# A change to a kernel

A Trainium2 kernel in Tile for eight cores. Each change is traced through the code before it is run; then its result is given, and at the end why.

## The inputs

From the reference program:

~~~python
kernel_name = 'mk_seq_preln_d1_jaxref_r8_9fd931'
~~~

The reference program's inputs, by name, type and shape, before any split over the cores:

~~~text
L0_attn_x: bfloat16 [16, 256, 128]
L0_attn_W_kv: bfloat16 [128, 32]
L0_attn_g_kv: bfloat16 [32]
L0_attn_W_kdec: bfloat16 [32, 128]
L0_attn_W_vdec: bfloat16 [32, 128]
L0_attn_W_q: bfloat16 [128, 64]
L0_attn_W_qdec: bfloat16 [64, 128]
L0_attn_W_krope: bfloat16 [128, 512]
L0_attn_W_qrope: bfloat16 [64, 512]
L0_attn_W_o: bfloat16 [128, 128]
L0_ffn_phi_w: bfloat16 [2048, 128]
L0_ffn_phi_b: bfloat16 [2048]
L0_ffn_expert_w: bfloat16 [64, 128, 128]
L0_ffn_expert_b: bfloat16 [64, 128]
~~~

## The kernel

This version passes the check below.

~~~python
from contextlib import ExitStack
import numpy as np
import ml_dtypes
import concourse.bass as bass
from concourse import mybir
AF = mybir.ActivationFunctionType
ALU = mybir.AluOpType
AX = mybir.AxisListType
F32 = mybir.dt.float32
BF = mybir.dt.bfloat16
def input_shard_spec():
    return {}
def _rope_np():
    inv = 1.0 / 10000.0 ** (np.arange(0, 32, 2, dtype=np.float32) / 32)
    fr = np.outer(np.arange(256, dtype=np.float32), inv)
    emb = np.concatenate([fr, fr], -1)
    return np.cos(emb).astype(np.float32), np.sin(emb).astype(np.float32)
def slow_path(tc, nc, ins, outs):
    x2 = ins["L0_attn_x"].rearrange("b t d -> (b t) d")
    o2 = outs[0].rearrange("b t d -> (b t) d")
    cos, sin = _rope_np()
    mask = np.zeros((128, 2, 256), np.float32)
    for qt in range(2):
        q = np.arange(128)[:, None] + 128 * qt
        mask[:, qt, :] = np.where(np.arange(256)[None, :] <= q, 0.0, -1e30)
    d_id = nc.inline_tensor(np.eye(128, dtype=np.float32).astype(ml_dtypes.bfloat16), name="slow_id")
    d_cs = nc.inline_tensor(np.stack([cos.T, sin.T], 1).copy(), name="slow_cs")
    d_mask = nc.inline_tensor(mask, name="slow_mask")
    x1d = nc.dram_tensor("slow_x1", [4096, 128], F32)
    with tc.sbuf_pool(name="slow_c", bufs=1) as cp, tc.sbuf_pool(name="slow_w", bufs=1) as wp, \
            tc.psum_pool(name="slow_p", bufs=2) as pp:
        dma = nc.sync.dma_start
        ident = cp.tile([128, 128], BF, name="s_ident")
        dma(out=ident[:], in_=d_id[:])
        cs = cp.tile([32, 2, 256], F32, name="s_cs")
        dma(out=cs[:], in_=d_cs[:])
        mk = cp.tile([128, 2, 256], F32, name="s_mk")
        dma(out=mk[:], in_=d_mask[:])
        W = {}
        for k, shp in (("W_kv", [128, 32]), ("W_q", [128, 64]), ("W_kdec", [32, 128]), ("W_vdec", [32, 128]),
                       ("W_qdec", [64, 128]), ("W_krope", [128, 512]), ("W_qrope", [64, 512]), ("W_o", [128, 128])):
            W[k] = cp.tile(shp, BF, name="s_" + k)
            dma(out=W[k][:], in_=ins["L0_attn_" + k][:, :])
        g = cp.tile([128, 32], BF, name="s_g")
        dma(out=g[:], in_=ins["L0_attn_g_kv"][:].unsqueeze(0).to_broadcast([128, 32]))
        for k, rows in (("W_krope", 128), ("W_qrope", 64)):
            r = cp.tile([rows, 16, 2, 16], BF, name="s_rot" + k)
            v = W[k][:].rearrange("p (h a b) -> p h a b", h=16, a=2)
            nc.vector.tensor_scalar(out=r[:, :, 0, :], in0=v[:, :, 1, :], scalar1=-1.0, scalar2=None, op0=ALU.mult)
            nc.vector.tensor_copy(out=r[:, :, 1, :], in_=v[:, :, 0, :])
            W["rot" + k] = r
        eps5 = cp.tile([128, 1], F32, name="s_eps5")
        nc.vector.memset(eps5[:], 1e-5)
        eps6 = cp.tile([128, 1], F32, name="s_eps6")
        nc.vector.memset(eps6[:], 1e-6)
        def rstd_of(var, eps, shape, tag):
            t = wp.tile(shape, F32, name="s_rs" + tag)
            nc.scalar.activation(out=t[:], in_=var, func=AF.Ln, bias=eps[:])
            nc.scalar.activation(out=t[:], in_=t[:], func=AF.Exp, scale=-0.5)
            return t
        def norm(src, dst, tag, clip=False):
            st = wp.tile([128, 6], F32, name="s_st" + tag)
            mv = wp.tile([128, 2], F32, name="s_mv" + tag)
            nc.vector.bn_stats(out=st[:], in_=src)
            nc.vector.bn_aggr(out=mv[:], in_=st[:])
            rs = rstd_of(mv[:, 1:2], eps5, [128, 1], tag)
            nc.vector.tensor_scalar(out=dst, in0=src, scalar1=mv[:, 0:1], scalar2=rs[:], op0=ALU.subtract, op1=ALU.mult)
        def tp(dst, src, rows=128, cols=128):
            ps = pp.tile([128, 128], BF, name="s_tp")
            nc.tensor.transpose(ps[:cols, :rows], src, ident[:rows, :rows])
            nc.vector.tensor_copy(out=dst, in_=ps[:cols, :rows])
        sc = 1.0 / np.sqrt(np.float32(40.0))
        with tc.For_i(0, 16, 1) as b:
            xs = wp.tile([128, 2, 128], BF, name="s_x")
            dma(out=xs[:], in_=x2[bass.ds(b * 256, 256), :].rearrange("(t p) d -> p t d", p=128))
            xn = wp.tile([128, 2, 128], BF, name="s_xn")
            xnT = wp.tile([128, 256], BF, name="s_xnT")
            for t in range(2):
                norm(xs[:, t, :], xn[:, t, :], "a")
                tp(xnT[:, t * 128:(t + 1) * 128], xn[:, t, :])
            kvn = wp.tile([128, 2, 32], BF, name="s_kvn")
            kvT = wp.tile([32, 256], BF, name="s_kvT")
            vv = wp.tile([128, 2, 128], BF, name="s_v")
            for t in range(2):
                ps = pp.tile([128, 512], F32, name="s_mm")
                nc.tensor.matmul(ps[:, :32], lhsT=xnT[:, t * 128:(t + 1) * 128], rhs=W["W_kv"][:], start=True, stop=True)
                sq = wp.tile([128, 32], F32, name="s_sq")
                ss = wp.tile([128, 1], F32, name="s_ss")
                kc = wp.tile([128, 32], F32, name="s_kc")
                nc.vector.tensor_copy(out=kc[:], in_=ps[:, :32])
                nc.vector.tensor_tensor(out=sq[:], in0=kc[:], in1=kc[:], op=ALU.mult)
                nc.vector.tensor_reduce(out=ss[:], in_=sq[:], axis=AX.X, op=ALU.add)
                nc.vector.tensor_scalar(out=ss[:], in0=ss[:], scalar1=1.0 / 32, scalar2=None, op0=ALU.mult)
                rs = rstd_of(ss[:], eps6, [128, 1], "kv")
                nc.vector.scalar_tensor_tensor(out=kvn[:, t, :], in0=kc[:], scalar=rs[:], in1=g[:], op0=ALU.mult, op1=ALU.mult)
                tp(kvT[:, t * 128:(t + 1) * 128], kvn[:, t, :], 128, 32)
                ps2 = pp.tile([128, 512], F32, name="s_mm")
                nc.tensor.matmul(ps2[:, :128], lhsT=kvT[:, t * 128:(t + 1) * 128], rhs=W["W_vdec"][:], start=True, stop=True)
                nc.vector.tensor_copy(out=vv[:, t, :], in_=ps2[:, :128])
            qcT = wp.tile([64, 256], BF, name="s_qcT")
            ps = pp.tile([128, 512], F32, name="s_mm")
            nc.tensor.matmul(ps[:64, :256], lhsT=W["W_q"][:], rhs=xnT[:], start=True, stop=True)
            nc.vector.tensor_copy(out=qcT[:], in_=ps[:64, :256])
            ao = wp.tile([128, 2, 128], BF, name="s_ao")
            for h in range(16):
                hr = slice(32 * h, 32 * h + 32)
                hc = slice(8 * h, 8 * h + 8)
                rr = []
                for nm, src, wk, wc in (("q", qcT, "W_qrope", "W_qdec"), ("k", xnT, "W_krope", "W_kdec")):
                    ps = pp.tile([128, 512], F32, name="s_mm")
                    nc.tensor.matmul(ps[:32, :256], lhsT=W[wk][:, hr], rhs=src[:], start=True, stop=True)
                    nc.tensor.matmul(ps[:32, 256:], lhsT=W["rot" + wk][:, h].rearrange("p a b -> p (a b)"), rhs=src[:], start=True, stop=True)
                    t1 = wp.tile([32, 256], F32, name="s_t1")
                    t2 = wp.tile([32, 256], F32, name="s_t2")
                    ro = wp.tile([32, 256], BF, name="s_ro" + nm)
                    nc.vector.tensor_tensor(out=t1[:], in0=ps[:32, :256], in1=cs[:, 0, :], op=ALU.mult)
                    nc.vector.tensor_tensor(out=t2[:], in0=ps[:32, 256:], in1=cs[:, 1, :], op=ALU.mult)
                    nc.vector.tensor_tensor(out=ro[:], in0=t1[:], in1=t2[:], op=ALU.add)
                    ps2 = pp.tile([128, 512], F32, name="s_mm")
                    nc.tensor.matmul(ps2[:8, :256], lhsT=W[wc][:, hc], rhs=(src if nm == "q" else kvT)[:], start=True, stop=True)
                    co = wp.tile([8, 256], BF, name="s_co" + nm)
                    nc.vector.tensor_copy(out=co[:], in_=ps2[:8, :256])
                    rr.append((ro, co))
                (qr, qc), (kr, kc) = rr
                P = wp.tile([128, 2, 256], BF, name="s_P")
                l = wp.tile([128, 2], F32, name="s_l")
                for qt in range(2):
                    qs = slice(qt * 128, qt * 128 + 128)
                    ps = pp.tile([128, 512], F32, name="s_mm")
                    nc.tensor.matmul(ps[:, :256], lhsT=qr[:, qs], rhs=kr[:], start=True, stop=False)
                    nc.tensor.matmul(ps[:, :256], lhsT=qc[:, qs], rhs=kc[:], start=False, stop=True)
                    sm = wp.tile([128, 256], F32, name="s_sm")
                    mx = wp.tile([128, 1], F32, name="s_mx")
                    nc.vector.tensor_tensor(out=sm[:], in0=ps[:, :256], in1=mk[:, qt, :], op=ALU.add)
                    nc.vector.tensor_reduce(out=mx[:], in_=sm[:], axis=AX.X, op=ALU.max)
                    nc.vector.tensor_scalar(out=mx[:], in0=mx[:], scalar1=-float(sc), scalar2=None, op0=ALU.mult)
                    nc.scalar.activation(out=P[:, qt, :], in_=sm[:], func=AF.Exp, bias=mx[:], scale=float(sc), accum_out=l[:, qt:qt + 1])
                nc.vector.reciprocal(out=l[:], in_=l[:])
                PT = wp.tile([128, 2, 256], BF, name="s_PT")
                for qt in range(2):
                    for kt in range(2):
                        tp(PT[:, kt, qt * 128:(qt + 1) * 128], P[:, qt, kt * 128:(kt + 1) * 128])
                for qt in range(2):
                    ps = pp.tile([128, 512], F32, name="s_mm")
                    for kt in range(2):
                        nc.tensor.matmul(ps[:, :8], lhsT=PT[:, kt, qt * 128:(qt + 1) * 128], rhs=vv[:, kt, hc], start=kt == 0, stop=kt == 1)
                    nc.vector.tensor_scalar(out=ao[:, qt, hc], in0=ps[:, :8], scalar1=l[:, qt:qt + 1], scalar2=None, op0=ALU.mult)
            for t in range(2):
                aoT = wp.tile([128, 128], BF, name="s_aoT")
                tp(aoT[:], ao[:, t, :])
                ps = pp.tile([128, 512], F32, name="s_mm")
                nc.tensor.matmul(ps[:, :128], lhsT=aoT[:], rhs=W["W_o"][:], start=True, stop=True)
                x1 = wp.tile([128, 128], F32, name="s_x1")
                nc.vector.tensor_tensor(out=x1[:], in0=ps[:, :128], in1=xs[:, t, :], op=ALU.add)
                dma(out=x1d[bass.ds(b * 256 + t * 128, 128), :], in_=x1[:])
        phiT = cp.tile([128, 2048], BF, name="s_phiT")
        for j in range(16):
            ph = wp.tile([128, 128], BF, name="s_ph")
            dma(out=ph[:], in_=ins["L0_ffn_phi_w"][j * 128:(j + 1) * 128, :])
            tp(phiT[:, j * 128:(j + 1) * 128], ph[:])
        brow = cp.tile([1, 2048], BF, name="s_brow")
        dma(out=brow[:], in_=ins["L0_ffn_phi_b"][:].unsqueeze(0))
        ones = cp.tile([1, 128], BF, name="s_ones")
        nc.vector.memset(ones[:], 1.0)
        acc = cp.tile([128, 16, 128], F32, name="s_acc")
        nc.vector.memset(acc[:], 0.0)
        Yt = cp.tile([128, 16, 128], BF, name="s_Yt")
        def logits(i, by_slot):
            x1 = wp.tile([128, 128], F32, name="f_x1")
            dma(out=x1[:], in_=x1d[bass.ds(i * 128, 128), :])
            xn = wp.tile([128, 128], BF, name="f_xn")
            norm(x1[:], xn[:], "f")
            xT = wp.tile([128, 128], BF, name="f_xT")
            tp(xT[:], xn[:])
            L = wp.tile([128, 2048], F32, name="f_L")
            for c in range(4):
                ps = pp.tile([128, 512], F32, name="s_mm")
                nc.tensor.matmul(ps[:], lhsT=xT[:], rhs=phiT[:, c * 512:(c + 1) * 512], start=True, stop=False)
                nc.tensor.matmul(ps[:], lhsT=ones[:], rhs=brow[:, c * 512:(c + 1) * 512], start=False, stop=True)
                nc.vector.tensor_copy(out=L[:, c * 512:(c + 1) * 512], in_=ps[:])
            if by_slot:
                view = lambda t: t[:].rearrange("p (n s) -> p s n", n=64)
                G, N = 32, 64
            else:
                view = lambda t: t[:].rearrange("p (n s) -> p n s", n=64)
                G, N = 64, 32
            m = wp.tile([128, G], F32, name="f_m")
            nc.vector.tensor_reduce(out=m[:], in_=view(L), axis=AX.X, op=ALU.max)
            nc.vector.tensor_tensor(out=view(L), in0=view(L), in1=m[:].unsqueeze(2).to_broadcast([128, G, N]), op=ALU.subtract)
            nc.scalar.activation(out=L[:], in_=L[:], func=AF.Exp)
            nc.vector.tensor_reduce(out=m[:], in_=view(L), axis=AX.X, op=ALU.add)
            nc.vector.reciprocal(out=m[:], in_=m[:])
            D = wp.tile([128, 2048], BF, name="f_D")
            nc.vector.tensor_tensor(out=view(D), in0=view(L), in1=m[:].unsqueeze(2).to_broadcast([128, G, N]), op=ALU.mult)
            return x1, xn, D
        with tc.For_i(0, 32, 1) as i:
            _, xn, D = logits(i, False)
            for c in range(4):
                ps = pp.tile([128, 512], F32, name="s_mm")
                for k in range(4):
                    j = 4 * c + k
                    nc.tensor.matmul(ps[:, k * 128:(k + 1) * 128], lhsT=D[:, j * 128:(j + 1) * 128], rhs=xn[:], start=True, stop=True)
                a = acc[:, 4 * c:4 * c + 4, :].rearrange("p a b -> p (a b)")
                nc.vector.tensor_tensor(out=a, in0=a, in1=ps[:], op=ALU.add)
        for j in range(16):
            a = acc[:, j, :]
            nc.vector.tensor_scalar(out=a, in0=a, scalar1=-33000.0, scalar2=65000.0, op0=ALU.max, op1=ALU.min)
            z = wp.tile([128, 128], F32, name="m_z")
            norm(a, z[:], "m")
            zt = wp.tile([128, 128], BF, name="m_zt")
            nc.scalar.activation(out=zt[:], in_=z[:], func=AF.Tanh)
            zT = wp.tile([128, 128], BF, name="m_zT")
            tp(zT[:], zt[:])
            we = wp.tile([128, 4, 128], BF, name="m_we")
            dma(out=we[:], in_=ins["L0_ffn_expert_w"][4 * j:4 * j + 4].rearrange("n d h -> d n h"))
            bb = wp.tile([128, 128], BF, name="m_bb")
            for k in range(4):
                dma(out=bb[32 * k:32 * k + 32, :], in_=ins["L0_ffn_expert_b"][4 * j + k:4 * j + k + 1, :].to_broadcast([32, 128]))
            ps = pp.tile([128, 512], F32, name="s_mm")
            for k in range(4):
                nc.tensor.matmul(ps[32 * k:32 * k + 32, :128], lhsT=zT[:, 32 * k:32 * k + 32], rhs=we[:, k, :], start=True, stop=True, tile_position=(0, 32 * k))
            nc.vector.tensor_tensor(out=Yt[:, j, :], in0=ps[:, :128], in1=bb[:], op=ALU.add)
        with tc.For_i(0, 32, 1) as i:
            x1, _, C = logits(i, True)
            CT = wp.tile([128, 16, 128], BF, name="f_CT")
            for j in range(16):
                tp(CT[:, j, :], C[:, j * 128:(j + 1) * 128])
            ps = pp.tile([128, 512], F32, name="s_mm")
            for j in range(16):
                nc.tensor.matmul(ps[:, :128], lhsT=CT[:, j, :], rhs=Yt[:, j, :], start=j == 0, stop=j == 15)
            ob = wp.tile([128, 128], BF, name="f_o")
            nc.vector.tensor_tensor(out=ob[:], in0=ps[:, :128], in1=x1[:], op=ALU.add)
            dma(out=o2[bass.ds(i * 128, 128), :], in_=ob[:])
from concourse.libnrt import PhysicalAddress
from concourse.kernels.custom_comms.operand import get_peer_info
PE, ACT, DVE, POOL, SP = (mybir.EngineType.PE, mybir.EngineType.Activation, mybir.EngineType.DVE,
                          mybir.EngineType.Pool, mybir.EngineType.SP)
GROUPS = [list(range(8))]
HEAT = 3
def _consts():
    P = np.arange(128)
    cos, sin = _rope_np()
    ident = np.eye(128, dtype=np.float32)
    sel_c = (P[:, None] // 8 == P[None, :] // 8).astype(np.float32)
    ones = np.full((128, 128), 1.0 / 128, np.float32)
    sel_r = (P[:, None] // 8 == np.arange(16)[None, :]).astype(np.float32)
    one = np.ones((128, 32), np.float32)
    cent = (ident - ones).astype(np.float32)
    pack = np.concatenate([ident, cos.T[P % 32], sin.T[P % 32], cent, sel_c, ones, sel_r, one], 1)
    return pack.astype(ml_dtypes.bfloat16), None
def fast_path(tc, nc, ins, outs):
    x2 = ins["L0_attn_x"].rearrange("b t d -> (b t) d")
    o2 = outs[0].rearrange("b t d -> (b t) d")
    pack, _ = _consts()
    d_pack = nc.inline_tensor(pack, name="c_pack")
    SC = float(1.0 / np.sqrt(np.float32(40.0)))
    with ExitStack() as st:
        cp = st.enter_context(tc.sbuf_pool(name="cp", bufs=1))
        wp = st.enter_context(tc.sbuf_pool(name="wp", bufs=3))
        pa = st.enter_context(tc.psum_pool(name="pa", bufs=2))
        po = st.enter_context(tc.psum_pool(name="po", bufs=1))
        pb = st.enter_context(tc.psum_pool(name="pb", bufs=1))
        pr = st.enter_context(tc.psum_pool(name="pr", bufs=2))
        def A():
            return pa.tile([128, 2, 512], F32, name="A")
        def R(dt=F32):
            return pr.tile([128, 512 if dt == F32 else 1024], dt, name="R")
        def B(dt=F32):
            return pb.tile([128, 512 if dt == F32 else 1024], dt, name="B")
        def O():
            return po.tile([128, 512], F32, name="O")
        pid = nc.sync.partition_id()
        nc.scalar.preload_act_table_set("natural_log_exp_and_others")
        xa = cp.tile([128, 2, 2, 128], BF, name="xa")
        nc.sync.dma_start(out=xa[:], in_=x2[bass.ds(pid * 512, 512), :].rearrange("(b p t) d -> p b t d", b=2, t=2))
        ct = cp.tile([128, pack.shape[1]], BF, name="ct")
        nc.scalar.dma_start(out=ct[:, 0:640], in_=d_pack[:, 0:640])
        ident = ct[:, 0:128]
        cst = ct[:, 128:640].rearrange("p (a t) -> p a t", a=2)
        cent, selC, onesm, selR, one = ct[:, 640:768], ct[:, 768:896], ct[:, 896:1024], ct[:, 1024:1040], ct[:, 1040:1072]
        W = {}
        def loadw(k, shp, eng):
            W[k] = cp.tile(shp, BF, name="w_" + k)
            eng.dma_start(out=W[k][:], in_=ins["L0_attn_" + k][:, :])
        loadw("W_krope", [128, 512], nc.gpsimd)
        W["W_qrope"] = cp.tile([128, 512], BF, name="w_qrope")
        nc.gpsimd.memset(W["W_qrope"][64:128, :], 0.0)
        nc.scalar.dma_start(out=W["W_qrope"][0:64, :], in_=ins["L0_attn_W_qrope"][:, :])
        W["W_q"] = cp.tile([128, 128], BF, name="w_q")
        for k in range(2):
            nc.sync.dma_start(out=W["W_q"][:, 64 * k:64 * k + 64], in_=ins["L0_attn_W_q"][:, :])
        loadw("W_kv", [128, 32], nc.gpsimd)
        loadw("W_kdec", [32, 128], nc.sync)
        loadw("W_qdec", [64, 128], nc.gpsimd)
        gcol = cp.tile([32, 1], BF, name="gcol")
        nc.sync.dma_start(out=gcol[:], in_=ins["L0_attn_g_kv"][:].unsqueeze(1))
        loadw("W_vdec", [32, 128], nc.sync)
        nc.sync.dma_start(out=ct[:, 640:], in_=d_pack[:, 640:])
        phiR = cp.tile([128, 1, 2048], BF, name="phiR")
        phin = cp.tile([128, 16, 128], BF, name="phin")
        nc.sync.dma_start(out=phin[:], in_=ins["L0_ffn_phi_w"].rearrange("(c p) d -> p c d", c=16))
        brow = cp.tile([1, 2048], BF, name="brow")
        nc.sync.dma_start(out=brow[:], in_=ins["L0_ffn_phi_b"][:].unsqueeze(0))
        loadw("W_o", [128, 128], nc.sync)
        we = cp.tile([128, 8, 128], BF, name="we")
        nc.sync.dma_start(out=we[:], in_=ins["L0_ffn_expert_w"][bass.ds(pid * 8, 8)].rearrange("n d h -> d n h"))
        be = cp.tile([1, 1024], BF, name="be")
        nc.sync.dma_start(out=be[:], in_=ins["L0_ffn_expert_b"].rearrange("n h -> (n h)")[bass.ds(pid * 1024, 1024)].unsqueeze(0))
        warm = cp.tile([128, 512], BF, name="warm")
        nc.vector.memset(warm[:], 0.0)
        hb = [None]
        def heat(n, dep=None):
            for _ in range(n):
                r = warm[:] if dep is None else dep
                nc.tensor.matmul(hb[0][:, 0:r.shape[-1]], lhsT=warm[0:r.shape[0], 0:128], rhs=r, start=True, stop=True)
        eps5 = cp.tile([128, 1], F32, name="eps5")
        nc.vector.memset(eps5[:], 1e-5)
        one1 = cp.tile([128, 1], F32, name="one1")
        nc.vector.memset(one1[:], 1.0)
        zero = cp.tile([1, 512], BF, name="zero")
        nc.vector.memset(zero[:], 0.0)
        eps6 = cp.tile([128, 1], F32, name="eps6")
        nc.vector.memset(eps6[:], 1e-6)
        oa = [cp.tile([128, 7, 256 + 2 * b], BF, name="oa%d" % b) for b in range(2)]
        for o in oa:
            nc.vector.memset(o[:], 0.0)
        kpad = cp.tile([32, 4, 4, 4, 8], BF, name="kpad")
        nc.vector.memset(kpad[:], 0.0)
        lns = cp.tile([128, 1600], F32, name="lns")
        def rstd_of(out, var, eps, scale=1.0):
            nc.scalar.activation(out=out, in_=var, func=AF.Ln, bias=eps, scale=scale)
            nc.scalar.activation(out=out, in_=out, func=AF.Exp, scale=-0.5)
        def stats(n, src, tag):
            mv = wp.tile([128, n, 2], F32, name="mv" + tag)
            for t in range(n):
                s6 = wp.tile([128, 6], F32, name="s6" + tag, bufs=4)
                nc.vector.bn_stats(out=s6[:], in_=src(t))
                nc.vector.bn_aggr(out=mv[:, t, :], in_=s6[:])
            rs = wp.tile([128, n], F32, name="rs" + tag)
            rstd_of(rs[:], mv[:, :, 1], eps5[:])
            return rs, mv
        def normalise(n, src, dst, rs, mv):
            for t in range(n):
                nc.vector.tensor_scalar(out=dst(t), in0=src(t), scalar1=mv[:, t, 0:1], scalar2=rs[:, t:t + 1],
                                        op0=ALU.subtract, op1=ALU.mult)
        x1 = cp.tile([128, 2, 2, 128], F32, name="x1")
        xn2 = cp.tile([128, 2, 2, 128], BF, name="xn2")
        xn2T = cp.tile([128, 2, 256], BF, name="xn2T")
        xn = cp.tile([128, 4, 128], BF, name="xn")
        xnT = cp.tile([128, 512], BF, name="xnT")
        qcT = cp.tile([128, 512], BF, name="qcT")
        kvT = cp.tile([32, 512], BF, name="kvT")
        va = [cp.tile([128, 2, 16, 9], BF, name="va%d" % b) for b in range(2)]
        kcm = [cp.tile([128, 4, 256], BF, name="kcm%d" % b) for b in range(2)]
        qc = [cp.tile([128, 256], BF, name="qc%d" % b) for b in range(2)]
        phiT = cp.tile([128, 16, 16, 8], BF, name="phiT")
        phf = phiT[:].rearrange("d q p r -> d (q p r)")
        Dh = [[cp.tile([128, 1024], BF, name="D%d%d" % (h, i)) for i in range(4)] for h in range(2)]
        CT = cp.tile([128, 16, 512], BF, name="CT")
        rcv = [cp.tile([128, 8, 128], BF, name="rcv%d" % h) for h in range(2)]
        snd = [cp.tile([128, 8, 128], BF, name="snd%d" % h) for h in range(2)]
        qd = cp.tile([128, 4, 4, 8], BF, name="permq")
        nc.gpsimd.memset(qd[64:128], 0.0)
        qdf = qd[:].rearrange("p j v c -> p (j v c)")
        gf = cp.tile([32, 1], F32, name="gf")
        def rot(k, rows, eng):
            r = cp.tile([rows, 16, 2, 16], BF, name="rot" + k)
            v = W[k][:].rearrange("p (h a b) -> p h a b", h=16, a=2)
            eng.tensor_scalar(out=r[:, :, 0, :], in0=v[:, :, 1, :], scalar1=-1.0, scalar2=None, op0=ALU.mult)
            eng.tensor_copy(out=r[:, :, 1, :], in_=v[:, :, 0, :])
            W["r" + k] = r[:].rearrange("p h a b -> p (h a b)")
        def phi_tp(c):
            tps = B(BF)
            for k in range(4):
                nc.tensor.transpose(tps[:, k * 128:(k + 1) * 128], phin[:, 4 * c + k, :], ident)
            nc.scalar.copy(out=phiR[:, 0, 512 * c:512 * c + 512], in_=tps[:, 0:512])
        def phi_prep(c):
            ps = R()
            sl = slice(512 * c, 512 * c + 512)
            nc.tensor.matmul(ps[:], lhsT=cent, rhs=phiR[:, 0, sl], start=True, stop=False)
            nc.tensor.matmul(ps[:], lhsT=onesm[0:1, :], rhs=brow[:, sl], start=False, stop=True)
            o = phiT[:, :, :, 2 * c:2 * c + 2].rearrange("d q p r -> d r q p")
            i_ = ps[:].rearrange("d (r q p) -> d r q p", r=2, q=16)
            (nc.vector.tensor_copy if c % 2 else nc.scalar.copy)(out=o, in_=i_)
        rope_t, pend = {}, []
        def flush():
            while pend:
                eng, d, tm = pend.pop()
                eng.tensor_tensor(out=d[:], in0=tm[:, 0, :], in1=tm[:, 1, :], op=ALU.add)
        def half(n):
            b, v, isq = n // 8, (n % 8) // 2, n % 2
            src, wk = (qcT, "W_qrope") if isq else (xnT, "W_krope")
            ps = R()[:].rearrange("p (a t) -> p a t", a=2)
            r = src[:, b * 256:b * 256 + 256]
            nc.tensor.matmul(ps[:, 0, :], lhsT=W[wk][:, v * 128:(v + 1) * 128], rhs=r, start=True, stop=True)
            nc.tensor.matmul(ps[:, 1, :], lhsT=W["r" + wk][:, v * 128:(v + 1) * 128], rhs=r, start=True, stop=True)
            tm = wp.tile([128, 2, 256], BF, name="ropet", bufs=4)
            nc.vector.tensor_tensor(out=tm[:], in0=ps, in1=cst, op=ALU.mult)
            flush()
            d = cp.tile([128, 256], BF, name="rope%d" % n)
            rope_t[n] = d
            if not isq and n > 4:
                nc.gpsimd.tensor_tensor(out=d[:], in0=tm[:, 0, :], in1=tm[:, 1, :], op=ALU.add)
            else:
                pend.append((nc.vector, d, tm))
        kpf = kpad[:].rearrange("p u j v c -> p u (j v c)")
        def content_k(b, c):
            ps = B()
            for v in range(2):
                nc.tensor.matmul(ps[:, v * 256:v * 256 + 256], lhsT=kpf[:, 2 * c + v, :], rhs=kvT[:, b * 256:b * 256 + 256], start=True, stop=True)
            nc.scalar.copy(out=kcm[b][:, 2 * c:2 * c + 2].rearrange("p v t -> p (v t)"), in_=ps[:])
        def content_qv(b):
            ps = B()
            nc.tensor.matmul(ps[:, 0:256], lhsT=qdf, rhs=qcT[:, b * 256:b * 256 + 256], start=True, stop=True)
            for t in range(2):
                nc.tensor.matmul(ps[:, 256 + t * 128:384 + t * 128], lhsT=kvT[:, b * 256 + t * 128:b * 256 + t * 128 + 128], rhs=W["W_vdec"][:], start=True, stop=True)
            nc.scalar.copy(out=qc[b][:], in_=ps[:, 0:256])
            nc.scalar.copy(out=va[b][:, :, :, 0:8], in_=ps[:, 256:512].rearrange("p (t h c) -> p t h c", t=2, h=16))
        pts, o4s = {}, {}
        def scores(v):
            b, u = v // 4, v % 4
            kr, qr = rope_t[2 * v], rope_t[2 * v + 1]
            tls = [A(), A()]
            for _ in range(HEAT):
                nc.tensor.matmul(tls[0][:, 0, 0:256], lhsT=warm[:, 0:128], rhs=warm[:, 0:256], start=True, stop=True)
            for ks, qs, os_ in ((slice(0, 128), slice(0, 256), slice(0, 256)), (slice(128, 256), slice(128, 256), slice(256, 384))):
                for part, src_k, src_q in ((0, kr, qr), (1, kcm[b][:, u], qc[b])):
                    for j in range(4):
                        rr = slice(32 * j, 32 * j + 32)
                        nc.tensor.matmul(tls[j // 2][:, j % 2, os_], lhsT=src_k[rr, ks], rhs=src_q[rr, qs], start=part == 0,
                                         stop=part == 1, tile_position=(32 * j, 0))
            pts[v] = []
            for i in range(2):
                pt = wp.tile([128, 2, 384], BF, name="pt", bufs=4)
                nc.scalar.activation(out=pt[:], in_=tls[i][:, :, 0:384], func=AF.Exp, scale=SC)
                dg = pt[:].rearrange("p h (x q) -> p h x q", x=3)[:, :, 0::2, :]
                nc.gpsimd.affine_select(out=dg, in_=dg, pattern=[[0, 2], [0, 2], [1, 128]], compare_op=ALU.is_ge,
                                        fill=0.0, base=0, channel_multiplier=-1)
                pts[v].append(pt)
        def values(v):
            b, u = v // 4, v % 4
            if u == 0:
                o4s[b] = O()[:, 0:288].rearrange("p (t h c) -> p t h c", t=2, h=16)
            o4, pp_ = o4s[b], pts.pop(v)
            for j in range(4):
                h = 4 * u + j
                q = pp_[j // 2][:, j % 2, :]
                nc.tensor.matmul(o4[:, 1, h, :], lhsT=q[:, 128:256], rhs=va[b][:, 0, h, :], start=True, stop=False)
                nc.tensor.matmul(o4[:, 1, h, :], lhsT=q[:, 256:384], rhs=va[b][:, 1, h, :], start=False, stop=True)
                nc.tensor.matmul(o4[:, 0, h, :], lhsT=q[:, 0:128], rhs=va[b][:, 0, h, :], start=True, stop=True)
        def chain2(b):
            o4 = o4s[b]
            rl = wp.tile([128, 2, 16], F32, name="rl")
            nc.vector.reciprocal(out=rl[:], in_=o4[:, :, :, 8])
            ao = wp.tile([128, 2, 16, 8], BF, name="ao")
            nc.vector.tensor_tensor(out=ao[:], in0=o4[:, :, :, 0:8], in1=rl[:].unsqueeze(3).to_broadcast([128, 2, 16, 8]), op=ALU.mult)
            yield
            nc.scalar.activation(out=lns[:, 1280 + 32 * b:1312 + 32 * b], in_=rl[:].rearrange("p t h -> p (t h)"), func=AF.Ln)
            tps = B(BF)
            for t in range(2):
                nc.tensor.transpose(tps[:, t * 128:(t + 1) * 128], ao[:, t].rearrange("p h c -> p (h c)"), ident)
            yield
            aoT = wp.tile([128, 256], BF, name="aoT")
            nc.vector.tensor_copy(out=aoT[:], in_=tps[:, 0:256])
            yield
            wps = B()
            av = aoT[:].rearrange("p (k t) -> p t k", t=2)
            for t in range(2):
                nc.tensor.matmul(wps[:, t * 128:(t + 1) * 128], lhsT=av[:, t, :], rhs=W["W_o"][:], start=True, stop=True)
            yield
            nc.vector.tensor_tensor(out=x1[:, b], in0=wps[:, 0:256].rearrange("p (t d) -> p t d", t=2), in1=xa[:, b], op=ALU.add)
            yield
            rs, mv = stats(2, lambda t: x1[:, b, t, :], "2")
            yield
            normalise(2, lambda t: x1[:, b, t, :], lambda t: xn2[:, b, t, :], rs, mv)
            yield
            tps = B(BF)
            for t in range(2):
                nc.tensor.transpose(tps[:, t * 128:(t + 1) * 128], xn2[:, b, t, :], ident)
            yield
            nc.vector.tensor_scalar(out=xn2T[:, b, :], in0=tps[:, 0:256], scalar1=1.0, scalar2=None, op0=ALU.add)
        Es, sms = {}, {}
        def logits(h, i):
            ps = A()
            lhsT = xn2T[:, i // 2, (i % 2) * 128:(i % 2) * 128 + 128]
            for k in range(2):
                o = (2 * h + k) * 512
                nc.tensor.matmul(ps[:, k, :], lhsT=lhsT, rhs=phf[:, o:o + 512], start=True, stop=True)
            E = wp.tile([128, 1024], BF, name="E", bufs=4)
            nc.scalar.activation(out=E[:], in_=ps[:].rearrange("p a c -> p (a c)"), func=AF.Exp)
            Es[h, i] = E
        def sums(h, i):
            e3 = Es[h, i][:].rearrange("p (e a r) -> p e a r", e=4, r=8)
            s1 = wp.tile([128, 4, 16, 8], BF, name="s1")
            nc.vector.tensor_tensor(out=s1[:], in0=e3[:, :, 0:16, :], in1=e3[:, :, 16:32, :], op=ALU.add)
            sm = O()
            for a in range(16):
                nc.tensor.matmul(sm[:, 0:32], lhsT=ident, rhs=s1[:, :, a, :], start=a == 0, stop=a == 15)
            sms[h, i] = sm
        def softmax(h, i):
            sm = sms.pop((h, i))
            e3 = Es.pop((h, i))[:].rearrange("p (e a r) -> p e a r", e=4, r=8)
            ln = lns[:, 1344 + 128 * h + 32 * i:1376 + 128 * h + 32 * i]
            nc.scalar.activation(out=ln, in_=sm[:, 0:32], func=AF.Ln)
            rb = wp.tile([128, 4, 8], BF, name="rb")
            nc.scalar.activation(out=rb[:].rearrange("p e r -> p (e r)"), in_=ln, func=AF.Exp, scale=-1.0)
            nc.vector.tensor_tensor(out=Dh[h][i][:].rearrange("p (e a r) -> p e a r", e=4, r=8), in0=e3,
                                    in1=rb[:].unsqueeze(2).to_broadcast([128, 4, 32, 8]), op=ALU.mult)
        xps_, xcnt = {}, {}
        def xtilde(h, i):
            if h not in xps_:
                xps_[h], xcnt[h] = [R(), R()], 0
                for p in xps_[h]:
                    nc.tensor.matmul(p[:], lhsT=zero[:, 0:128], rhs=zero[:], start=True, stop=False, skip_group_check=True)
            xcnt[h] += 1
            for q in range(8):
                nc.tensor.matmul(xps_[h][q // 4][:, (q % 4) * 128:(q % 4) * 128 + 128], lhsT=Dh[h][i][:, q * 128:q * 128 + 128],
                                 rhs=xn2[:, i // 2, i % 2, :], start=False, stop=xcnt[h] == 4, skip_group_check=True)
        def evict(h):
            nc.vector.tensor_copy(out=snd[h][:, 0:4].rearrange("p q d -> p (q d)"), in_=xps_[h][0][:])
            nc.scalar.copy(out=snd[h][:, 4:8].rearrange("p q d -> p (q d)"), in_=xps_[h][1][:])
        def combine(b, g):
            cols = slice(b * 256, b * 256 + 256)
            ps = A()
            for k in range(4):
                nc.tensor.matmul(ps[:, k // 2, (k % 2) * 256:(k % 2) * 256 + 256],
                                 lhsT=phiT[:, 4 * g + k].rearrange("d p r -> d (p r)"), rhs=xn2T[:, b, :], start=True, stop=True)
            nc.scalar.activation(out=CT[:, 4 * g:4 * g + 4, cols], in_=ps[:].rearrange("p a (k t) -> p (a k) t", k=2), func=AF.Exp)
        def combine_sum(b):
            cols = slice(b * 256, b * 256 + 256)
            sps = R()
            for a in range(2):
                for e in range(8):
                    nc.tensor.matmul(sps[:, a * 256:a * 256 + 256], lhsT=selC, rhs=CT[:, 2 * e + a, cols], start=e == 0, stop=e == 7)
            ln = lns[:, 256 + 512 * b:768 + 512 * b]
            nc.scalar.activation(out=ln, in_=sps[:], func=AF.Ln)
            rc = cp.tile([128, 2, 256], BF, name="rc%d" % b)
            nc.scalar.activation(out=rc[:].rearrange("p a t -> p (a t)"), in_=ln, func=AF.Exp, scale=-1.0)
            for e in range(4):
                v = CT[:, 4 * e:4 * e + 4, cols].rearrange("p (e a) t -> p e a t", a=2)
                nc.vector.tensor_tensor(out=v, in0=v, in1=rc[:].unsqueeze(1).to_broadcast([128, 2, 2, 256]), op=ALU.mult)
        order = st.enter_context(ExitStack())
        order.enter_context(tc.manual_schedule(engines={PE, ACT, DVE, POOL}))
        hb[0] = B()
        heat(18)
        for b in range(2):
            nc.gpsimd.memset(va[b][:, :, :, 8:9], 1.0)
        rs, mv = stats(4, lambda t: xa[:, t // 2, t % 2, :], "1")
        rot("W_krope", 128, nc.vector)
        rot("W_qrope", 128, nc.gpsimd)
        for v in range(4):
            nc.gpsimd.tensor_copy(out=kpad[:, v, :, v, :], in_=W["W_kdec"][:].rearrange("p (v j c) -> p v j c", v=4, j=4)[:, v])
        nc.gpsimd.tensor_copy(out=gf[:], in_=gcol[:])
        nc.gpsimd.tensor_copy(out=qd[0:64], in_=W["W_qdec"][:].rearrange("p (v j c) -> p j v c", v=4, j=4))
        normalise(4, lambda t: xa[:, t // 2, t % 2, :], lambda t: xn[:, t, :], rs, mv)
        for b in range(2):
            tps = R(BF)
            for t in range(2):
                nc.tensor.transpose(tps[:, t * 128:(t + 1) * 128], xn[:, 2 * b + t, :], ident)
            nc.scalar.copy(out=xnT[:, b * 256:b * 256 + 256].rearrange("d (p t) -> d t p", t=2),
                           in_=tps[:, 0:256].rearrange("d (t p) -> d t p", t=2))
        qps, kps = A(), O()
        nc.tensor.matmul(qps[:, 0, 0:256], lhsT=W["W_q"][:], rhs=xnT[:, 0:256], start=True, stop=True)
        nc.scalar.copy(out=qcT[:, 0:256], in_=qps[:, 0, 0:256])
        half(0)
        for t in range(4):
            nc.tensor.matmul(kps[:, 32 * t:32 * t + 32], lhsT=xnT[:, t * 128:(t + 1) * 128], rhs=W["W_kv"][:], start=True, stop=True)
        ss = cp.tile([128, 4], F32, name="ss")
        junk = cp.tile([128, 4, 32], F32, name="junk")
        nc.scalar.activation(out=junk[:].rearrange("p a c -> p (a c)"), in_=kps[:, 0:128], func=AF.Square)
        nc.vector.tensor_reduce(out=ss[:], in_=junk[:], axis=AX.X, op=ALU.add)
        rs = cp.tile([128, 4], F32, name="rskv")
        rstd_of(rs[:], ss[:], eps6[:], 1.0 / 32)
        nc.tensor.matmul(qps[:, 1, 0:256], lhsT=W["W_q"][:], rhs=xnT[:, 256:512], start=True, stop=True)
        half(1)
        nc.scalar.copy(out=qcT[:, 256:512], in_=qps[:, 1, 0:256])
        phi_tp(0)
        kvn = cp.tile([128, 4, 32], BF, name="kvn")
        nc.vector.tensor_tensor(out=kvn[:], in0=kps[:, 0:128].rearrange("p (t c) -> p t c", t=4),
                                in1=rs[:].unsqueeze(2).to_broadcast([128, 4, 32]), op=ALU.mult)
        half(2)
        hb[0] = O()
        heat(2)
        tp2 = po.tile([128, 1024], BF, name="O")
        for t in range(4):
            nc.tensor.transpose(tp2[:32, t * 128:(t + 1) * 128], kvn[:, t, :], ident)
        nc.scalar.activation(out=kvT[:, 0:256], in_=tp2[:32, 0:256], func=AF.Copy, scale=gf[:])
        half(3)
        phi_tp(1)
        cps, ps = A(), B()
        for v in range(4):
            nc.tensor.matmul(cps[:, v // 2, (v % 2) * 256:(v % 2) * 256 + 256], lhsT=kpf[:, v, :], rhs=kvT[:, 0:256], start=True, stop=True)
            if v == 1:
                nc.tensor.matmul(ps[:, 0:256], lhsT=qdf, rhs=qcT[:, 0:256], start=True, stop=True)
        nc.scalar.copy(out=kcm[0][:, 0], in_=cps[:, 0, 0:256])
        nc.vector.tensor_copy(out=qc[0][:], in_=ps[:, 0:256])
        flush()
        for t in range(2):
            nc.tensor.matmul(ps[:, 256 + t * 128:384 + t * 128], lhsT=kvT[:, t * 128:t * 128 + 128], rhs=W["W_vdec"][:], start=True, stop=True)
        hb[0] = R()
        heat(2)
        scores(0)
        nc.vector.tensor_copy(out=kcm[0][:, 1:4].rearrange("p v t -> p (v t)"), in_=cps[:].rearrange("p a t -> p (a t)")[:, 256:1024])
        nc.vector.tensor_copy(out=va[0][:, :, :, 0:8], in_=ps[:, 256:512].rearrange("p (t h c) -> p t h c", t=2, h=16))
        nc.vector.tensor_scalar(out=kvT[:, 256:512], in0=tp2[:32, 256:512], scalar1=gf[:], scalar2=None, op0=ALU.mult)
        ch = None
        for v in range(9):
            if v < 6:
                half(2 * v + 4)
                half(2 * v + 5)
            if v == 6:
                flush()
            if v < 2:
                content_k(1, v)
            if v == 2:
                content_qv(1)
            if v in (3, 4):
                phi_tp(v - 1)
            if v in (2, 3):
                phi_prep(v - 2)
            if v in (5, 6):
                phi_prep(v - 3)
            if v:
                values(v - 1)
            if v < 7:
                scores(v + 1)
            if v == 4:
                ch = chain2(0)
            for _ in range(3):
                if ch:
                    next(ch, None)
        for _ in ch:
            pass
        order.close()
        units = [(0, 0), (1, 0), (0, 1), (1, 1), (0, 2), (0, 3), (1, 2), (1, 3)]
        ch = chain2(1)
        with tc.collective(replica_groups=GROUPS, shared_outs=[r[:] for r in rcv], sems=2, stream="x") as cc:
            incs = []
            def send(h):
                evict(h)
                incs.append(cc.remote_dma_broadcast_einops(rcv[h][:].rearrange("p q d -> p (q d)"), snd[h][:].rearrange("p q d -> p (q d)"),
                                                           remote_sem=cc.sems[h], rearrange="R (p S) f -> S (p R) f"))
            next(ch, None)
            logits(*units[0])
            next(ch, None)
            next(ch, None)
            logits(*units[1])
            next(ch, None)
            sums(*units[0])
            next(ch, None)
            for u in range(8):
                if u + 2 < 8:
                    if u + 2 == 4:
                        for _ in ch:
                            pass
                    logits(*units[u + 2])
                next(ch, None)
                if u + 1 < 8:
                    sums(*units[u + 1])
                softmax(*units[u])
                next(ch, None)
                if u == 6:
                    xtilde(0, 3)
                    send(0)
                    xtilde(1, 0)
                    xtilde(1, 1)
                    xtilde(1, 2)
                elif u >= 1 and units[u - 1][0] == 0:
                    xtilde(*units[u - 1])
            xtilde(1, 3)
            send(1)
            for h in range(2):
                cc.wait_inc(cc.sems[h], incs[h], acquire=[rcv[h][:]])
        for g in range(3):
            combine(0, g)
        xps = B()
        for q in range(16):
            nc.tensor.matmul(xps[:, q * 16:q * 16 + 16], lhsT=rcv[q // 8][:, q % 8, :], rhs=selR, start=True, stop=True)
        xc = cp.tile([128, 256], BF, name="xc")
        nc.vector.tensor_scalar(out=xc[:], in0=xps[:, 0:256], scalar1=-33000.0, scalar2=65000.0, op0=ALU.max, op1=ALU.min)
        combine(0, 3)
        mps = O()
        nc.tensor.matmul(mps[:, 0:256], lhsT=onesm, rhs=xc[:], start=True, stop=True)
        xm = cp.tile([128, 256], F32, name="xm")
        nc.vector.tensor_tensor(out=xm[:], in0=xc[:], in1=mps[:, 0:256], op=ALU.subtract)
        xq = cp.tile([128, 256], BF, name="xq")
        nc.vector.tensor_tensor(out=xq[:], in0=xm[:], in1=xm[:], op=ALU.mult)
        nc.tensor.matmul(mps[:, 256:512], lhsT=onesm, rhs=xq[:], start=True, stop=True)
        rz = cp.tile([128, 256], F32, name="rz")
        rstd_of(rz[:], mps[:, 256:512], eps5[:])
        nc.vector.tensor_tensor(out=xm[:], in0=xm[:], in1=rz[:], op=ALU.mult)
        zt = cp.tile([128, 256], BF, name="zt")
        nc.scalar.activation(out=rz[:], in_=xm[:], func=AF.Exp, scale=-2.0)
        nc.scalar.activation(out=rz[:], in_=rz[:], func=AF.Ln, bias=one1[:])
        nc.scalar.activation(out=rz[:], in_=rz[:], func=AF.Exp, scale=-1.0)
        nc.vector.tensor_scalar(out=zt[:], in0=rz[:], scalar1=2.0, scalar2=-1.0, op0=ALU.mult, op1=ALU.add)
        yps = [O(), B()]
        for k in range(2):
            nc.tensor.matmul(yps[k][:32, :], lhsT=one[0:1, :], rhs=be[:, k * 512:(k + 1) * 512], start=True, stop=False, skip_group_check=True)
        for e in range(8):
            nc.tensor.matmul(yps[e // 4][:32, (e % 4) * 128:(e % 4) * 128 + 128], lhsT=zt[:, 32 * e:32 * e + 32], rhs=we[:, e, :], start=False, stop=True, skip_group_check=True)
        yv = cp.tile([32, 2, 512], BF, name="yv")
        nc.vector.tensor_copy(out=yv[:, 0], in_=yps[0][:32, :])
        nc.scalar.copy(out=yv[:, 1], in_=yps[1][:32, :])
        ya = cp.tile([128, 2, 1024], BF, name="ya")
        with tc.collective(replica_groups=GROUPS, shared_outs=[ya[:]], sems=1, stream="y") as cc:
            inc = cc.remote_dma_broadcast_einops(ya[:], yv[:].rearrange("p a f -> p (a f)"), remote_sem=cc.sems[0],
                                                 repeat="R (b p) f -> S (p R) b f", sizes={"b": 2})
            cc.wait_inc(cc.sems[0], inc, acquire=[ya[:]])
        combine_sum(0)
        for g in range(4):
            combine(1, g)
        combine_sum(1)
        ob = [cp.tile([128, 256 + 2 * b], BF, name="ob%d" % b) for b in range(2)]
        fl = cp.tile([128, 3], F32, name="fl")
        for k, sl in enumerate((slice(256, 768), slice(768, 1280), slice(1280, 1600))):
            ok = wp.tile([128, 512], BF, name="ok")[:, 0:sl.stop - sl.start]
            sq = wp.tile([128, 512], F32, name="sq")[:, 0:sl.stop - sl.start]
            nc.gpsimd.tensor_tensor(out=sq, in0=lns[:, sl], in1=lns[:, sl], op=ALU.mult)
            nc.gpsimd.tensor_scalar(out=ok, in0=sq, scalar1=1600.0, scalar2=None, op0=ALU.is_lt)
            nc.vector.tensor_reduce(out=fl[:, k:k + 1], in_=ok, axis=AX.X, op=ALU.min)
        fm = cp.tile([128, 1], F32, name="fm")
        nc.vector.tensor_reduce(out=fm[:], in_=fl[:], axis=AX.X, op=ALU.min)
        for k in range(2):
            nc.vector.tensor_scalar(out=ob[1][:, 256 + k:257 + k], in0=fm[:], scalar1=-1.0, scalar2=1.0, op0=ALU.mult, op1=ALU.add)
        with tc.collective(replica_groups=GROUPS, shared_outs=[o[:] for o in oa], sems=2, stream="o") as cc:
            for b in range(2):
                ps = B()
                for t in range(2):
                    for q in range(16):
                        nc.tensor.matmul(ps[:, t * 128:t * 128 + 128], lhsT=CT[:, q, b * 256 + t * 128:b * 256 + t * 128 + 128],
                                         rhs=ya[:, q % 2, (q // 2) * 128:(q // 2) * 128 + 128], start=q == 0, stop=q == 15)
                nc.vector.tensor_tensor(out=ob[b][:, 0:256], in0=ps[:, 0:256], in1=x1[:, b].rearrange("p t d -> p (t d)"), op=ALU.add)
            for arm in tc.SwitchCoreId([POOL], n=128):
                rank = arm.logical % 8
                chip = {}
                for k in range(8):
                    pa_ = PhysicalAddress.from_rid_pnc(arm.pa.rid, k, arm.node_id_4)
                    chip[pa_.to_logical() % 8] = pa_
                if rank:
                    info = get_peer_info(arm.pa, chip[0])
                    for b in range(2):
                        cc.remote_dma(oa[b][:, rank - 1], ob[b][:], remote_sem=cc.sems[b], pid=info.peer_pid,
                                      routing_id=info.peer_routing_id, dma_engine_mask=info.peer_dma_mask)
                else:
                    cc.wait_entry_barrier(synchronizes=[o[:] for o in oa])
                    tot = sum(bin(get_peer_info(chip[r], chip[0]).peer_dma_mask).count("1") for r in range(1, 8))
                    for b in range(2):
                        cc.wait_inc(cc.sems[b], tot, acquire=[oa[b][:]])
        ov = o2.rearrange("(r b p t) d -> p b r t d", r=8, b=2, t=2)
        for b in range(2):
            nc.sync.dma_start(out=ov[:, b, 0], in_=ob[b][:, 0:256].rearrange("p (t d) -> p t d", t=2))
        for b in range(2):
            (nc.scalar if b else nc.sync).dma_start(out=ov[:, b, 1:8], in_=oa[b][:, :, 0:256].rearrange("p r (t d) -> p r t d", t=2))
        fs = cp.tile([128, 2], BF, name="fs")
        with nc.allow_low_precision("counts up to 8"):
            nc.vector.tensor_reduce(out=fs[:, 0:1], in_=oa[1][:, :, 256], axis=AX.X, op=ALU.add)
        nc.vector.tensor_tensor(out=fs[:, 0:1], in0=fs[:, 0:1], in1=ob[1][:, 256:257], op=ALU.add)
        fp = O()
        nc.tensor.matmul(fp[0:1, 0:1], lhsT=one[:, 0:1], rhs=fs[:, 0:1], start=True, stop=True)
        fi = cp.tile([1, 1], mybir.dt.int32, name="fi")
        nc.vector.tensor_copy(out=fi[:], in_=fp[0:1, 0:1])
        return nc.values_load(fi[:], min_val=0, max_val=1024)
def kernel(tc, ins, outs):
    nc = tc.nc
    bad = fast_path(tc, nc, ins, outs)
    with tc.If(bad != 0):
        slow_path(tc, nc, ins, outs)
~~~

## The check

Each version is built for the chip and then run in the instruction-level simulator with its race detector on. The run must end, and the outputs must be finite and agree with the reference within bounds. A version can fail by a data race, a semaphore race, a deadlock, NaN or inf, wrong values, a read of memory that it has not written, or a refusal by the build. The simulator fills memory that was never written with NaN and refuses most reads of bytes that still belong to an earlier tile. Tile gives a tile its slot at its first write; tiles of one tag take their slots in the order in which the code first writes them, while other ready work may be reordered; a deadlock over slots is found when the kernel is built.

## Change 1, to the kernel above

~~~diff
--- before.py
+++ after.py
@@ -296,11 +296,11 @@
         nc.sync.dma_start(out=gcol[:], in_=ins["L0_attn_g_kv"][:].unsqueeze(1))
         loadw("W_vdec", [32, 128], nc.sync)
         nc.sync.dma_start(out=ct[:, 640:], in_=d_pack[:, 640:])
-        phiR = cp.tile([128, 1, 2048], BF, name="phiR")
         phin = cp.tile([128, 16, 128], BF, name="phin")
-        nc.sync.dma_start(out=phin[:], in_=ins["L0_ffn_phi_w"].rearrange("(c p) d -> p c d", c=16))
-        brow = cp.tile([1, 2048], BF, name="brow")
-        nc.sync.dma_start(out=brow[:], in_=ins["L0_ffn_phi_b"][:].unsqueeze(0))
+        nc.sync.dma_start(out=phin[:], in_=ins["L0_ffn_phi_w"].rearrange("(p s) d -> p s d", s=16))
+        bnat = cp.tile([128, 16], BF, name="bnat")
+        nc.sync.dma_start(out=bnat[:], in_=ins["L0_ffn_phi_b"].rearrange("(p s) -> p s", s=16))
+        ph2 = cp.tile([128, 16, 128], BF, name="ph2")
         loadw("W_o", [128, 128], nc.sync)
         we = cp.tile([128, 8, 128], BF, name="we")
         nc.sync.dma_start(out=we[:], in_=ins["L0_ffn_expert_w"][bass.ds(pid * 8, 8)].rearrange("n d h -> d n h"))
@@ -369,18 +369,16 @@
             eng.tensor_scalar(out=r[:, :, 0, :], in0=v[:, :, 1, :], scalar1=-1.0, scalar2=None, op0=ALU.mult)
             eng.tensor_copy(out=r[:, :, 1, :], in_=v[:, :, 0, :])
             W["r" + k] = r[:].rearrange("p h a b -> p (h a b)")
+        def phi_sub(c):
+            s4 = slice(4 * c, 4 * c + 4)
+            nc.gpsimd.tensor_tensor(out=ph2[:, s4], in0=phin[:, s4], in1=phin[:, s4, 0:1].to_broadcast([128, 4, 128]), op=ALU.subtract)
+            nc.gpsimd.tensor_copy(out=ph2[:, s4, 0], in_=bnat[:, s4])
         def phi_tp(c):
             tps = B(BF)
             for k in range(4):
-                nc.tensor.transpose(tps[:, k * 128:(k + 1) * 128], phin[:, 4 * c + k, :], ident)
-            nc.scalar.copy(out=phiR[:, 0, 512 * c:512 * c + 512], in_=tps[:, 0:512])
-        def phi_prep(c):
-            ps = R()
-            sl = slice(512 * c, 512 * c + 512)
-            nc.tensor.matmul(ps[:], lhsT=cent, rhs=phiR[:, 0, sl], start=True, stop=False)
-            nc.tensor.matmul(ps[:], lhsT=onesm[0:1, :], rhs=brow[:, sl], start=False, stop=True)
-            o = phiT[:, :, :, 2 * c:2 * c + 2].rearrange("d q p r -> d r q p")
-            i_ = ps[:].rearrange("d (r q p) -> d r q p", r=2, q=16)
+                nc.tensor.transpose(tps[:, k * 128:(k + 1) * 128], ph2[:, 4 * c + k, :], ident)
+            o = phiT[:, :, 4 * c:4 * c + 4, :].rearrange("d q p r -> d p r q")
+            i_ = tps[:, 0:512].rearrange("d (p r q) -> d p r q", p=4, r=8)
             (nc.vector.tensor_copy if c % 2 else nc.scalar.copy)(out=o, in_=i_)
         rope_t, pend = {}, []
         def flush():
@@ -478,7 +476,8 @@
             for t in range(2):
                 nc.tensor.transpose(tps[:, t * 128:(t + 1) * 128], xn2[:, b, t, :], ident)
             yield
-            nc.vector.tensor_scalar(out=xn2T[:, b, :], in0=tps[:, 0:256], scalar1=1.0, scalar2=None, op0=ALU.add)
+            nc.vector.tensor_copy(out=xn2T[:, b, :], in_=tps[:, 0:256])
+            nc.vector.memset(xn2T[0:1, b, :], 1.0)
         Es, sms = {}, {}
         def logits(h, i):
             ps = A()
@@ -574,7 +573,8 @@
         nc.tensor.matmul(qps[:, 1, 0:256], lhsT=W["W_q"][:], rhs=xnT[:, 256:512], start=True, stop=True)
         half(1)
         nc.scalar.copy(out=qcT[:, 256:512], in_=qps[:, 1, 0:256])
-        phi_tp(0)
+        for c in range(4):
+            phi_sub(c)
         kvn = cp.tile([128, 4, 32], BF, name="kvn")
         nc.vector.tensor_tensor(out=kvn[:], in0=kps[:, 0:128].rearrange("p (t c) -> p t c", t=4),
                                 in1=rs[:].unsqueeze(2).to_broadcast([128, 4, 32]), op=ALU.mult)
@@ -586,7 +586,6 @@
             nc.tensor.transpose(tp2[:32, t * 128:(t + 1) * 128], kvn[:, t, :], ident)
         nc.scalar.activation(out=kvT[:, 0:256], in_=tp2[:32, 0:256], func=AF.Copy, scale=gf[:])
         half(3)
-        phi_tp(1)
         cps, ps = A(), B()
         for v in range(4):
             nc.tensor.matmul(cps[:, v // 2, (v % 2) * 256:(v % 2) * 256 + 256], lhsT=kpf[:, v, :], rhs=kvT[:, 0:256], start=True, stop=True)
@@ -608,26 +607,23 @@
             if v < 6:
                 half(2 * v + 4)
                 half(2 * v + 5)
-            if v == 6:
+            if v == 5:
                 flush()
             if v < 2:
                 content_k(1, v)
             if v == 2:
                 content_qv(1)
-            if v in (3, 4):
-                phi_tp(v - 1)
-            if v in (2, 3):
-                phi_prep(v - 2)
-            if v in (5, 6):
-                phi_prep(v - 3)
+            if 3 <= v < 7:
+                phi_tp(v - 3)
             if v:
                 values(v - 1)
             if v < 7:
                 scores(v + 1)
             if v == 4:
                 ch = chain2(0)
-            for _ in range(3):
-                if ch:
+                next(ch)
+            if v > 6:
+                for _ in range(5):
                     next(ch, None)
         for _ in ch:
             pass
~~~

### Trace

1. The hunks, in order.
 - Loads: `phiR` (4096 bytes per partition) and `brow` go. `phin` is loaded by "(p s) d -> p s d". New `bnat` [128,16] is loaded from `L0_ffn_phi_b`, and new `ph2` [128,16,128] is declared.
 - Helpers: `phi_sub(c)` is new on Pool. `phi_tp` transposes `ph2` into a B tile and writes `phiT` directly. `phi_prep`, with its R tile, goes.
 - `chain2`, last segment: the add of 1.0 becomes a copy, plus a memset of partition 0 of `xn2T` to 1.0.
 - Prologue: `phi_tp(0)` gives way to four `phi_sub` calls, and `phi_tp(1)` goes.
 - Main loop: `flush` moves from v=6 to v=5, `phi_tp` runs at v=3..6, and the `chain2(0)` steps are spread differently.

2. Load layout. The old native row was n = c*128+p. The old `phi_prep` sent n = 256*r + 16*q + p to `phiT[d,q,p,r]`, since `i_` split 512 columns as (r=2, q=16, p=16) and `o` took r at 2c..2c+1. The new load gives `phin[P,s,d]` = row 16P+s. With n = 256r+16q+p, this means P = 16r+q and s = p. Transposing `ph2[:, 4*c+k, :]` gives `tps[d, 128k+P]`, and `i_` reads it as "d (p r q)" with p=4, r=8, hence q=16, so column 128k+16r+q. `o` is `phiT[:, :, 4c:4c+4, :]` rearranged to d p r q, so it lands at `phiT[d,q,4c+k,r]`.
 Trips: c=0,k=0,P=0 is row 0, to q=0,p=0,r=0. c=2,k=1,P=37 has s=9, so row 601 = 256*2+16*5+9, to q=5,p=9,r=2. c=3,k=3,P=127 is row 2047, to q=15,p=15,r=7. All three agree with the old map, and c=0..3 cover p=0..15 whole.

3. Bias layout. `bnat` by "(p s) -> p s" holds b[16P+s] at [P,s]. `ph2[:, s4, 0]` is [128,4], the shape of `bnat[:, s4]`. After the transpose, d=0 of each column is the bias of that same row. The indices agree.

4. Is the arithmetic the same? Old: sum over d of (x_d+1)*(phi_d - mean + b/128). With sum x = 0 this is x·phi + b. New: x_0 is replaced by 1 and phi_0's place by b, so the logit is b + sum over d≥1 of x_d*(phi_d - phi_0). The missing d=0 term would be x_0*(phi_0-phi_0)=0, so the sum equals x·phi - phi_0*sum(x) + b. `xn2` is normalised over all 128 features without a gain, so sum(x) is zero up to bf16 rounding: about sqrt(128) times roughly 0.002, some 0.02 times phi_0. The old form carried a comparable rounding in bf16 (x+1). The bias is now carried exactly in bf16. Does anyone else read `xn2T`, expecting the +1? `logits` and `combine` both multiply it by `phiT`, so both use the new pairing. `xtilde` uses `xn2`, which is untouched. No value fault.

5. Can the row overwrite be lost? `tensor_copy(out=xn2T[:, b, :])` then `memset(xn2T[0:1, b, :], 1.0)` are both on DVE and overlap in partition 0. The Trainium skill warns that the drain between Vector instructions is not a data-visibility fence. Tile records the write-after-write through the tile's access history and emits the wait. The readers, matmuls in `logits` and `combine`, come later in code and depend on both writes. Partition start 0 and a bf16 SBUF output are legal for a memset.

6. Pool operands. `tensor_tensor(out=ph2[:, s4], in0=phin[:, s4], in1=phin[:, s4, 0:1].to_broadcast([128, 4, 128]))` touches SBUF only, in two free dims, with the size-1 last dim broadcast. GpSimd cannot reach PSUM, and none is used. The copy that follows writes column 0 of the same partitions. The page on the Pool engine warns about data that a different Q7 core wrote. Here every partition stays on its own core, and Tile orders the overlap anyway. `phin` and `bnat` are written by sync-queue DMAs before the reads in code order, so Tile's waits cover them. All 16 groups of `ph2` are written by c=0..3 before the first `phi_tp`.

7. Can Pool waiting for `phin` stall into a cycle? Manual order makes Pool meet the four `phi_sub` pairs before the `affine_select` of `scores(0)` and the rope additions of n>4. They wait only on two sync DMAs, which wait for no compute. `W_krope`, `W_kv` and `W_qdec` are issued on Pool earlier in code. It is a delay only.

8. B slot, one buffer. `hb[0] = B()` takes 18 warm-up writes and is not read. Next is `ps` in `cps, ps = A(), B()`, whose last read is the `va[0]` copy before the loop. v=0,1: `content_k`, each evacuated at once. v=2: `content_qv`, evacuated by two copies. v=3..6: `phi_tp(0..3)`, each with four transposes and one copy by ACT or DVE in turn. Does a `chain2(0)` B tile straddle one of these? Only the first segment runs at v=4, and it touches no B. At v=7 segments 2 to 6 run: `tps` is written then read, then `wps` is written then read. At v=8 segments 7 to 9 run: `tps` is written then read. Each tile is finished before the next first write, so no slot cycle arises. Each `phi_tp` uses 512 bf16 columns, 1 KiB of one bank, in unit step and even count, which is the form in which 2-byte transposes land right.

9. Generator. v=4: `ch = chain2(0)` then `next(ch)` runs segment 1, the reciprocal and `ao`, which hold all readers of `o4s[0]`. `values(3)` at the same v=4 finished that tile just before. `values(4)` at v=5 first writes the next O tile (bufs=1), after those reads. v=5,6: nothing. v=7: five steps. v=8: three more segments end it, and the default None absorbs the extra steps. `rl` and `ao` stay alive from v=4 to v=7, and no other tile of those tags is made until `chain2(1)`. `ch` is used only at v≥4, so no None is stepped.

10. `flush` at v=5. After `half(15)` the pending entry is n=15, and flush writes `rope_t[15]` then. Its reader is `scores(7)` at v=6. Is anything appended after v=5? `half` runs only for v<6, so the list stays empty. `half(14)` goes straight to Pool. The read follows the write.

11. R slots: without `phi_prep` only `half` and `hb[0]=R()` use them before `xtilde`, so pressure falls. Every group of `phiT` is written by v=6, before `logits(0,0)` after `order.close()`. No surviving line uses `phiR`, `brow` or `phi_prep` in the fast path; `slow_path` has its own `s_brow`. `cent` is merely unused.

12. Access patterns of the new evacuation: `o` has three free dims with steps 8, 1, 128, and `i_` is contiguous. Reading bf16 from PSUM is allowed for ACT and DVE, and the output is SBUF. Space shrinks: about 8 KiB per partition goes, and 4128 bytes come.

13. Weighing: no fault was found. The riskiest new accesses are the row-0 memset of `xn2T` paired with the bias in `ph2[:, s4, 0]`, closed by the zero-sum identity and the matching index 16P+s, and the B reuse at v=3..8, closed by `chain2(0)` holding no B tile before v=7. The forecast is that the version passes; the remaining doubt is rounding against bounds that are not printed.

Verdict before the run: it passes the check (chance of passing: 90 in 100).

### Result

The version passed the check.

## Why change 1 passed

A near version deadlocked:

~~~text
concourse.bass_interp.DeadlockException: Deadlock detected!
Tile B_725 (needed by I-726, InstMatmult from kernel.py::380) is waiting for a slot of tag 'B' (without tag= or offset=, a tile's tag is its name) of pool 'pb' (bufs=1); all of that tag's slots are held by B_667.
Tile R_1107 (needed by I-1109, InstMatmult from kernel.py::514) is waiting for a slot of tag 'R' (without tag= or offset=, a tile's tag is its name) of pool 'pr' (bufs=2); all of that tag's slots are held by R_933, R_934.
If the tiles on a line above must be live at the same time, raise bufs= for their tag or give some of them another tag.
[cut]
~~~

From that version to this one (the hunks that bear on the fault; 4 others are left out):

~~~diff
--- before.py
+++ after.py
@@ -370,17 +370,15 @@
             eng.tensor_copy(out=r[:, :, 1, :], in_=v[:, :, 0, :])
             W["r" + k] = r[:].rearrange("p h a b -> p (h a b)")
+        def phi_sub(c):
+            s4 = slice(4 * c, 4 * c + 4)
+            nc.gpsimd.tensor_tensor(out=ph2[:, s4], in0=phin[:, s4], in1=phin[:, s4, 0:1].to_broadcast([128, 4, 128]), op=ALU.subtract)
+            nc.gpsimd.tensor_copy(out=ph2[:, s4, 0], in_=bnat[:, s4])
         def phi_tp(c):
             tps = B(BF)
             for k in range(4):
-                nc.tensor.transpose(tps[:, k * 128:(k + 1) * 128], phin[:, 4 * c + k, :], ident)
-            nc.scalar.copy(out=phiR[:, 0, 512 * c:512 * c + 512], in_=tps[:, 0:512])
-        def phi_prep(c):
-            ps = B()
-            sl = slice(512 * c, 512 * c + 512)
-            nc.tensor.matmul(ps[:], lhsT=cent, rhs=phiR[:, 0, sl], start=True, stop=False)
-            nc.tensor.matmul(ps[:], lhsT=onesm[0:1, :], rhs=brow[:, sl], start=False, stop=True)
-            o = phiT[:, :, :, 2 * c:2 * c + 2].rearrange("d q p r -> d r q p")
-            i_ = ps[:].rearrange("d (r q p) -> d r q p", r=2, q=16)
-            nc.vector.tensor_copy(out=o, in_=i_)
+                nc.tensor.transpose(tps[:, k * 128:(k + 1) * 128], ph2[:, 4 * c + k, :], ident)
+            o = phiT[:, :, 4 * c:4 * c + 4, :].rearrange("d q p r -> d p r q")
+            i_ = tps[:, 0:512].rearrange("d (p r q) -> d p r q", p=4, r=8)
+            (nc.vector.tensor_copy if c % 2 else nc.scalar.copy)(out=o, in_=i_)
         rope_t, pend = {}, []
         def flush():
@@ -615,18 +614,15 @@
             if v == 2:
                 content_qv(1)
-            if v in (3, 4):
-                phi_tp(v - 1)
+            if 3 <= v < 7:
+                phi_tp(v - 3)
             if v:
                 values(v - 1)
             if v < 7:
                 scores(v + 1)
-            if v in (0, 1):
-                phi_prep(v)
-            if v in (4, 5):
-                phi_prep(v - 2)
             if v == 4:
                 ch = chain2(0)
-            for _ in range(2 if v < 6 else 4):
-                if ch:
+                next(ch)
+            if v > 6:
+                for _ in range(5):
                     next(ch, None)
         for _ in ch:
~~~

The easiest place to break is the single `B` slot (`bufs=1`) while `chain2(0)` interleaves with the phi work under `manual_schedule`.

In the near version `range(2 if v < 6 else 4)` ran two steps of `chain2(0)` at v=4. The second writes its transposes into a `B` tile whose only reader, the `aoT` copy, is step 3. That step came only after `phi_prep(3)` at v=5. Counting from the hunk header, `kernel.py::380` is the `cent` matmul after `ps = B()` in `phi_prep`. It waits for the slot, and DVE meets that `phi_prep`'s `tensor_copy` before the `aoT` copy that would free it. So B_667 is likely the chain's `tps` and B_725 likely `phi_prep(3)`'s `ps`. The R line is likely a consequence: R_1107 looks like `xtilde`'s second pair, waiting on an eviction queued behind the block.

Here `phi_prep` is gone, `next(ch)` at v=4 stops before any `B` tile, and nothing steps at v=5 or 6. `phi_tp` at v=3 to 6 empties each tile in its own call. At v=7 five steps write and read `tps` and `wps`; at v=8 the last transposes are written and copied. The rule comes from the message and the code: under a fixed engine order, a slot's last reader must not be queued behind work that waits for the slot's next writer.

On a chip. No chip run of this version is shown, and a pass in the simulator leaves that open.

The trace in hindsight. The forecast was right. Steps 8 and 9 decided it: `chain2(0)` has nine segments, one run at v=4, five at v=7, three at v=8, and no `B` tile is held across a `phi_tp`.

Step 11 is false in "only `half` and `hb[0]=R()` use them before `xtilde`": two `R(BF)` tiles for the `xnT` transposes also come first. Both are read by `nc.scalar.copy` in the same trip, so its conclusion stands.

Recounted and right: row 601 to q=5, p=9, r=2; output steps 8, 1, 128; 8192 bytes out against 4128 in.

The result settles the rounding doubt left in steps 4 and 13 for the check's inputs. Steps 5 and 6 lean on Tile ordering overlapping writes.

To carry over. When work moves between steps of a generator under a manual schedule with a one-slot PSUM tag, list which tile each pause leaves unread, and check that no other first write to that tag comes before its reader in code order.
